# A change to a kernel

A Trainium2 kernel in Tile for eight cores. Each change is traced through the code before it is run; then its result is given, and at the end why.

## The inputs

From the reference program:

~~~python
kernel_name = 'mk_flamingo_gated_d1_seqx_r4_5f0d0f'
~~~

The reference program's inputs, by name, type and shape, before any split over the cores:

~~~text
x: bfloat16 [32, 112, 256]
ctx_1024: bfloat16 [32, 375, 256]
fside_Bx16_0: bfloat16 [32, 16]
g_xattn: bfloat16 [1]
g_ffn: bfloat16 [1]
L0_xattn_ln1_w: bfloat16 [256]
L0_xattn_ln1_b: bfloat16 [256]
L0_xattn_ln2_w: bfloat16 [256]
L0_xattn_ln2_b: bfloat16 [256]
L0_xattn_Wq: bfloat16 [256, 1024]
L0_xattn_Wkv: bfloat16 [256, 2048]
L0_xattn_Wout: bfloat16 [1024, 256]
L0_ffn_w1: bfloat16 [1024, 256]
L0_ffn_b1: bfloat16 [1024]
L0_ffn_w2: bfloat16 [256, 1024]
L0_ffn_b2: bfloat16 [256]
~~~

## The kernel

This version passes the check below.

~~~python
import concourse.bass as bass
import concourse.tile as tile
from concourse import mybir
from concourse.masks import make_identity
CORES = ("core_a", "core_b", "hbm")
BF = mybir.dt.bfloat16
F16 = mybir.dt.float16
F32 = mybir.dt.float32
AF = mybir.ActivationFunctionType
OP = mybir.AluOpType
AX = mybir.AxisListType
NB = 4
S = 112
L = 375
D = 256
H = 16
DH = 64
F = 1024
EPS = 1e-5
MAGIC = 1536.0
GPAD = 8 * S + 16
NWARM = 15
def input_shard_spec():
    return {
        "x": (CORES, None, None),
        "ctx_1024": (CORES, None, None),
        "fside_Bx16_0": (CORES, None),
        "L0_ffn_w1": (CORES, None),
        "L0_ffn_w2": (None, CORES),
    }
def kernel(tc: tile.TileContext, ins: dict, outs: list) -> None:
    nc = tc.nc
    x, ctx, fs = ins["x"], ins["ctx_1024"], ins["fside_Bx16_0"]
    Wq, Wkv, Wout = ins["L0_xattn_Wq"], ins["L0_xattn_Wkv"], ins["L0_xattn_Wout"]
    w1, w2 = ins["L0_ffn_w1"], ins["L0_ffn_w2"]
    out = outs[0]
    V, A, G, PE = nc.vector, nc.scalar, nc.gpsimd, nc.tensor
    with (
        tc.tile_pool(name="cst", bufs=1) as cst,
        tc.tile_pool(name="wk", bufs=2) as wk,
        tc.tile_pool(name="sm", bufs=4) as sm,
        tc.tile_pool(name="pq", bufs=2, space=bass.MemoryType.PSUM) as pq,
        tc.tile_pool(name="pg", bufs=4, space=bass.MemoryType.PSUM) as pg,
    ):
        cx = cst.tile([128, 12, D], BF, name="cx")
        cflat = ctx[:, :, :].rearrange("b l d -> (b l) d")
        xs = cst.tile([S, NB, D], BF, name="xs")
        wkv = cst.tile([128, 2, 2 * H * DH], BF, name="wkv")
        wq = cst.tile([128, 2, H * DH], BF, name="wq")
        w1l = cst.tile([128, D], BF, name="w1l")
        w2l = cst.tile([128, 2, 128], BF, name="w2l")
        wo = cst.tile([128, 8, D], BF, name="wo")
        prm = cst.tile([4, 128], BF, name="prm")
        prm2 = cst.tile([4, 128], BF, name="prm2")
        fsb = cst.tile([128, NB, H], BF, name="fsb")
        gts = cst.tile([128, 2], BF, name="gts")
        b1z = cst.tile([128, F], BF, name="b1z")
        G.memset(b1z[:], 0.0)
        b2b = cst.tile([128, D], BF, name="b2b")
        def load_ctx(g):
            hi = min(3, (1500 - g * 384) // 128)
            nc.sync.dma_start(
                out=cx[:, 3 * g:3 * g + hi, :],
                in_=cflat[g * 384:g * 384 + hi * 128, :].rearrange("(t p) d -> p t d", p=128),
            )
        def load_prm(i):
            nm = ["L0_xattn_ln1_w", "L0_xattn_ln1_b", "L0_xattn_ln2_w", "L0_xattn_ln2_b"][i]
            nc.sync.dma_start(out=(prm, prm2)[i // 2][2 * (i % 2):2 * (i % 2) + 2, :], in_=ins[nm][:].rearrange("(k p) -> k p", p=128))
        load_ctx(0)
        nc.scalar.dma_start(out=wkv[:, :, 0:1024], in_=Wkv[:, 0:1024].rearrange("(k p) n -> p k n", p=128))
        nc.sync.dma_start(out=xs[:], in_=x[:, :, :].rearrange("b s d -> s b d"))
        nc.scalar.dma_start(out=wq[:], in_=Wq[:, :].rearrange("(k p) n -> p k n", p=128))
        for i in range(4):
            load_prm(i)
        nc.sync.dma_start(out=fsb[:].rearrange("p b h -> p (b h)"), in_=fs[:, :].rearrange("b h -> (b h)").partition_broadcast(128))
        nc.scalar.dma_start(out=wkv[:, :, 1024:2048], in_=Wkv[:, 1024:2048].rearrange("(k p) n -> p k n", p=128))
        load_ctx(1)
        nc.sync.dma_start(out=gts[:, 0:1], in_=ins["g_xattn"][:].partition_broadcast(128))
        nc.sync.dma_start(out=gts[:, 1:2], in_=ins["g_ffn"][:].partition_broadcast(128))
        load_ctx(2)
        load_ctx(3)
        nc.sync.dma_start(out=cx[0:92, 11, :], in_=cflat[1408:1500, :])
        nc.sync.dma_start(out=wo[:], in_=Wout[:, :].rearrange("(k p) n -> p k n", p=128))
        nc.sync.dma_start(out=w1l[:], in_=w1[:, :])
        nc.sync.dma_start(out=w2l[:], in_=w2[:, :].rearrange("(k p) n -> p k n", p=128))
        nc.sync.dma_start(out=b1z[0:2, :], in_=ins["L0_ffn_b1"][:].partition_broadcast(2))
        nc.sync.dma_start(out=b2b[:], in_=ins["L0_ffn_b2"][:].partition_broadcast(128))
        pre = cst.tile([128, 1], F32, name="pre")
        V.memset(pre[:], 0.0)
        A.activation(pre[:], pre[:], AF.Exp)
        idb = cst.tile([128, 128], BF, name="idb")
        warm = cst.tile([128, 512], BF, name="warm")
        V.memset(warm[:], 0.0)
        wps2 = pq.tile([128, 2, 512], F32, name="wps", tag="qk")
        wps = wps2[:, 0, :]
        for i in range(NWARM):
            PE.matmul(wps, warm[:, 0:128], warm[:], start=True, stop=True)
        make_identity(nc, idb[:])
        mgc = cst.tile([128, 1], F32, name="mgc")
        V.memset(mgc[:], MAGIC)
        idh = cst.tile([128, 128], F16, name="idh")
        G.tensor_copy(idh[:], idb[:])
        ones = cst.tile([128, 128], F32, name="ones")
        V.memset(ones[:], 1.0)
        mhalf = cst.tile([128, 8], F32, name="mhalf")
        V.memset(mhalf[:], -0.5)
        pT = [[cst.tile([128, 3, GPAD], BF, name=f"pT{i}{g}") for g in range(2)] for i in range(NB)]
        vt = [cst.tile([128, 3, H, DH + 1], BF, name=f"vt{b}") for b in range(NB)]
        tg = cst.tile([128, 2], F32, name="tg")
        znT = cst.tile([128, 2, 1536], BF, name="znT")
        V.memset(znT[:, :, 1500:1536], 0.0)
        def rpow(dst, src, n):
            G.tensor_tensor(out=dst, in0=src, in1=mhalf[0:src.shape[0], 0:n], op=OP.pow)
        mvc = cst.tile([128, 12, 2], F32, name="mvc")
        rc = cst.tile([128, 12], F32, name="rc")
        zc = cx
        def ctx_stats(g):
            for t in range(3 * g, 3 * g + 3):
                n = 92 if t == 11 else 128
                st = sm.tile([128, 6], F32, name="stc")
                V.bn_stats(st[0:n, :], cx[0:n, t, :])
                V.bn_aggr(mvc[0:n, t, :], st[0:n, :])
            parts = [(3 * g, 3, 128)] if g < 3 else [(9, 2, 128), (11, 1, 92)]
            for (t0, nt, n) in parts:
                vv = sm.tile([128, 3], F32, name="vv")
                if g == 0:
                    V.tensor_scalar(vv[0:n, 0:nt], mvc[0:n, t0:t0 + nt, 1], EPS, None, op0=OP.add)
                else:
                    G.tensor_scalar(vv[0:n, 0:nt], mvc[0:n, t0:t0 + nt, 1], 1.0, EPS, op0=OP.mult, op1=OP.add)
                rpow(rc[0:n, t0:t0 + nt], vv[0:n, 0:nt], nt)
            yield
            for (t0, nt, n) in parts:
                if g:
                    nm = sm.tile([128, 3], F32, name="nm")
                    G.tensor_scalar(nm[0:n, 0:nt], mvc[0:n, t0:t0 + nt, 0], -1.0, 0.0, op0=OP.mult, op1=OP.add)
                    G.tensor_tensor(out=nm[0:n, 0:nt], in0=nm[0:n, 0:nt], in1=rc[0:n, t0:t0 + nt], op=OP.mult)
                for t in range(t0, t0 + nt):
                    if g == 0:
                        V.tensor_scalar(zc[0:n, t, :], cx[0:n, t, :], mvc[0:n, t, 0:1], rc[0:n, t:t + 1], op0=OP.subtract, op1=OP.mult)
                    else:
                        G.tensor_scalar(zc[0:n, t, :], cx[0:n, t, :], rc[0:n, t:t + 1], nm[0:n, t - t0:t - t0 + 1], op0=OP.mult, op1=OP.add)
        def ctx_T(g):
            for k in range(2):
                tp = pg.tile([128, 384], BF, name="tp", tag="g")
                w = 0
                for j in range(3):
                    t = 3 * g + j
                    n = 92 if t == 11 else 128
                    PE.transpose(tp[:, w:w + n], zc[0:n, t, k * 128:(k + 1) * 128], idb[0:n, 0:n])
                    w += n
                if g == 0 and k == 1:
                    A.activation(znT[:, k, 0:w], tp[:, 0:w], AF.Identity, scale=prc[:, k:k + 1], bias=prc[:, 2 + k:3 + k])
                else:
                    V.tensor_scalar(znT[:, k, g * 384:g * 384 + w], tp[:, 0:w], prc[:, k:k + 1], prc[:, 2 + k:3 + k], op0=OP.mult, op1=OP.add)
                yield
        prc = cst.tile([128, 8], F32, name="prc")
        def params(i):
            pp = wps2[:, 1, 8 * i:8 * i + 2].bitcast(BF)
            PE.transpose(pp, (prm, prm2)[i][:], idb[0:4, 0:4])
            V.tensor_copy(prc[:, 4 * i:4 * i + 4], pp)
        mvx = cst.tile([S, NB, 2], F32, name="mvx")
        zx = cst.tile([S, NB, D], BF, name="zx")
        zxT = cst.tile([128, 2, NB * S], BF, name="zxT")
        def xln():
            st6 = sm.tile([S, NB, 6], F32, name="st6")
            for b in range(2):
                V.bn_stats(st6[:, b, :], xs[:, b, :])
            yield
            for b in range(2, NB):
                V.bn_stats(st6[:, b, :], xs[:, b, :])
            for b in range(NB):
                V.bn_aggr(mvx[:, b, :], st6[:, b, :])
            ve = sm.tile([S, NB], F32, name="ve")
            V.tensor_scalar(ve[:], mvx[:, :, 1], 1.0 + EPS, EPS * EPS, op0=OP.mult, op1=OP.add)
            r2 = sm.tile([S, NB], F32, name="r2")
            rpow(r2[:], ve[:], NB)
            yield
            for b in range(NB):
                V.tensor_scalar(zx[:, b, :], xs[:, b, :], mvx[:, b, 0:1], r2[:, b:b + 1], op0=OP.subtract, op1=OP.mult)
                if b % 2:
                    yield
        qsh = cst.tile([128, 8, NB], F32, name="qsh")
        qsc = cst.tile([128, 8, NB], F32, name="qsc")
        def qparams():
            for half in range(2):
                sl = slice(half * 64, half * 64 + 64)
                V.tensor_copy(qsh[sl, :, :], fsb[sl, :, half::2].rearrange("p b t -> p t b"))
            V.tensor_scalar(qsc[:], qsh[:], 1.0, None, op0=OP.add)
        qT = cst.tile([128, 8, NB * S], BF, name="qT")
        qf = [cst.tile([128, 8, S], F32, name=f"qf{i}") for i in range(1)]
        def xT():
            for k in range(2):
                tp = pg.tile([128, NB * S], BF, name="tp", tag="g")
                for b in range(NB):
                    PE.transpose(tp[:, b * S:(b + 1) * S], zx[:, b, k * 128:(k + 1) * 128], idb[0:S, 0:S])
                V.tensor_scalar(zxT[:, k, :], tp[:], prc[:, 4 + k:5 + k], prc[:, 6 + k:7 + k], op0=OP.mult, op1=OP.add)
                yield
        def qproj(b):
            bank = [pg.tile([128, 512], F32, name="psq", tag="g")[:] for _ in range(2)]
            for m in range(8):
                for k in range(2):
                    PE.matmul(bank[m // 4][:, (m % 4) * S:(m % 4 + 1) * S], wq[:, k, m * 128:(m + 1) * 128],
                              zxT[:, k, b * S:(b + 1) * S], start=(k == 0), stop=(k == 1))
            if b == 0:
                for m in range(8):
                    qo, pi = qT[:, m, b * S:(b + 1) * S], bank[m // 4][:, (m % 4) * S:(m % 4 + 1) * S]
                    if m >= 4:
                        V.tensor_scalar(qo, pi, qsc[:, m, b:b + 1], qsh[:, m, b:b + 1], op0=OP.mult, op1=OP.add)
                    else:
                        A.activation(qo, pi, AF.Identity, scale=qsc[:, m, b:b + 1], bias=qsh[:, m, b:b + 1])
            else:
                f = qf[0]
                for a in range(2):
                    V.tensor_tensor(out=f[:, 4 * a:4 * a + 4, :], in0=bank[a][:, 0:4 * S].rearrange("p (m q) -> p m q", q=S),
                                    in1=qsc[:, 4 * a:4 * a + 4, b:b + 1].to_broadcast([128, 4, S]), op=OP.mult)
                G.tensor_tensor(out=qT[:, :, b * S:(b + 1) * S], in0=f[:], in1=qsh[:, :, b:b + 1].to_broadcast([128, 8, S]), op=OP.add)
            yield
        kT = [cst.tile([128, 8, 378], BF, name=f"kT{b}") for b in range(3)]
        kT.append(kT[0])
        def kproj(b):
            for m in range(8):
                ps = pg.tile([128, 378], F32, name="psk", tag="g")
                for k in range(2):
                    PE.matmul(ps[:], wkv[:, k, m * 128:(m + 1) * 128], znT[:, k, b * L:b * L + 378], start=(k == 0), stop=(k == 1))
                if m % 4 if b else m % 2:
                    V.tensor_copy(kT[b][:, m, :], ps[:])
                else:
                    A.copy(kT[b][:, m, :], ps[:])
                yield
        def vproj(b):
            for t in range(3):
                for n in range(2):
                    ps = pg.tile([128, 512], F32, name="psv", tag="g")
                    for k in range(2):
                        PE.matmul(ps[:], znT[:, k, b * L + 125 * t:b * L + 125 * t + 128],
                                  wkv[:, k, 1024 + n * 512:1024 + (n + 1) * 512], start=(k == 0), stop=(k == 1))
                    src = ps[:].rearrange("p (h d) -> p h d", d=DH)
                    if t == 2 or b > 0 and n:
                        A.copy(vt[b][:, t, 8 * n:8 * n + 8, 0:DH], src)
                    else:
                        V.tensor_copy(vt[b][:, t, 8 * n:8 * n + 8, 0:DH], src)
                    yield
        x1 = cst.tile([S, NB, D], F32, name="x1")
        last_exp = []
        def qk_exp(b):
            P = pT[b]
            for g in range(2):
                for t in range(3):
                    qk = pq.tile([128, 2, 512], F32, name="qk", tag="qk")
                    for j in range(4):
                        m = 4 * g + j
                        for par in range(2):
                            sl = slice(par * 64, par * 64 + 64)
                            PE.matmul(qk[:, par, j * S:(j + 1) * S], kT[b][sl, m, 125 * t:125 * t + 128],
                                      qT[sl, m, b * S:(b + 1) * S], start=True, stop=True)
                    e = A.activation(
                        P[g][0:125, t, 0:8 * S].rearrange("p (j r q) -> p r j q", r=2, q=S),
                        qk[0:125, :, 0:4 * S].rearrange("p r (j q) -> p r j q", q=S),
                        AF.Exp, scale=0.125)
                    last_exp[:] = [e]
                    yield
        rsall = cst.tile([S, NB, H], F32, name="rsall")
        def av_out(b):
            P = pT[b]
            at = wk.tile([S, H, DH], BF, name="at")
            for g in range(2):
                av = pq.tile([128, 2, 512], F32, name="av", tag="qk")
                for i in range(8):
                    for t in range(3):
                        PE.matmul(av[:, i // 4, (i % 4) * 65:(i % 4) * 65 + 65], P[g][0:125, t, i * S:i * S + 128],
                                  vt[b][0:125, t, 8 * g + i, :], start=(t == 0), stop=(t == 2))
                    if i == 3:
                        yield
                a4 = av[0:S, :, 0:260].rearrange("p a (h d) -> p a h d", d=DH + 1)
                rs = rsall[:, b, 8 * g:8 * g + 8].rearrange("p (a h u) -> p a h u", a=2, u=1)
                V.reciprocal(rs, a4[:, :, :, DH:DH + 1])
                V.tensor_tensor(out=at[:, 8 * g:8 * g + 8, :].rearrange("p (a h) d -> p a h d", a=2), in0=a4[:, :, :, 0:DH],
                                in1=rs.to_broadcast([S, 2, 4, DH]), op=OP.mult)
                yield
            tp = pg.tile([128, 8 * S], BF, name="tpa", tag="g")
            for m in range(8):
                PE.transpose(tp[:, m * S:(m + 1) * S], at[:, 2 * m:2 * m + 2, :].rearrange("p h d -> p (h d)"), idb[0:S, 0:S])
            aT = wk.tile([128, 8 * S], BF, name="aT")
            V.tensor_copy(aT[:], tp[:])
            yield
            po = pg.tile([S, D], F32, name="po", tag="g")
            for m in range(8):
                PE.matmul(po[:], aT[:, m * S:(m + 1) * S], wo[:, m, :], start=(m == 0), stop=(m == 7))
            V.scalar_tensor_tensor(out=x1[:, b, :], in0=po[:], scalar=tg[0:S, 0:1], in1=xs[:, b, :], op0=OP.mult, op1=OP.add)
            yield
        wall = cst.tile([128, 8, 512], BF, name="wall")
        wsall = cst.tile([128, 8, 2], F32, name="wsall")
        ws = cst.tile([128, 2], F32, name="ws")
        wloc = cst.tile([128, 512], BF, name="wloc")
        wdq = cst.tile([128, 2], F32, name="wdq")
        wsc = cst.tile([128, 2], F32, name="wsc")
        wcf = cst.tile([128, 3], F32, name="wcf")
        junk = cst.tile([128, F], BF, name="junk")
        def wabs():
            A.activation(junk[:, 0:D], w1l[:], AF.Abs, accum_out=ws[:, 0:1])
            A.activation(junk[:, 0:D], w2l[:].rearrange("p k f -> p (k f)"), AF.Abs, accum_out=ws[:, 1:2])
            gather(wsall[:], ws[:], 4)
            yield
        def wquant():
            red = sm.tile([128, 2], F32, name="red")
            V.tensor_reduce(red[:], wsall[:].rearrange("p r i -> p i r"), axis=AX.X, op=OP.add)
            pt = pg.tile([128, 2], F32, name="pt", tag="g")
            PE.matmul(pt[:], ones[:], red[:], start=True, stop=True)
            V.tensor_scalar(wdq[:], pt[:], 1.0 / (D * F), 1e-5, op0=OP.mult, op1=OP.max)
            V.reciprocal(wsc[:], wdq[:])
            wh = cst.tile([128, 512], F16, name="wh")
            V.tensor_scalar(wh[:, 0:D], w1l[:], wsc[:, 0:1], MAGIC, op0=OP.mult, op1=OP.add)
            V.tensor_scalar(wh[:, D:2 * D], w2l[:].rearrange("p k f -> p (k f)"), wsc[:, 1:2], MAGIC, op0=OP.mult, op1=OP.add)
            V.tensor_scalar(wh[:], wh[:], MAGIC - 1.0, MAGIC + 1.0, op0=OP.max, op1=OP.min)
            yield
            tp = pg.tile([128, 512], F16, name="tpw", tag="g")
            for k in range(4):
                PE.transpose(tp[:, k * 128:(k + 1) * 128], wh[:, k * 128:(k + 1) * 128], idh[:])
            V.tensor_scalar(wloc[:], tp[:], MAGIC, None, op0=OP.subtract)
            gather(wall[:], wloc[:], 5)
            V.tensor_scalar(wcf[:, 0:1], wsc[:, 0:1], 127.0, None, op0=OP.mult)
            V.tensor_scalar(wcf[:, 1:2], wdq[:, 0:1], 1.0 / 127.0, None, op0=OP.mult)
            V.tensor_scalar(wcf[:, 2:3], wdq[:, 1:2], 1.0 / 127.0, tg[:, 1:2], op0=OP.mult, op1=OP.mult)
            yield
        oloc = [cst.tile([S, D], BF, name=f"oloc{b}") for b in range(NB)]
        tb2 = cst.tile([128, D], F32, name="tb2")
        icT = [cst.tile([128, S], BF, name=f"icT{i}") for i in range(2)]
        for i in range(2):
            G.memset(icT[i][:], 0.0)
        def ffn(b):
            st = sm.tile([S, 6], F32, name="fst")
            mv = sm.tile([S, 2], F32, name="fmv")
            V.bn_stats(st[:], x1[:, b, :])
            V.bn_aggr(mv[:], st[:])
            c = sm.tile([S, 8], F32, name="fc")
            G.tensor_scalar(c[:, 0:1], mv[:, 1:2], 1.0 + EPS, EPS * EPS, op0=OP.mult, op1=OP.add)
            rpow(c[:, 3:4], c[:, 0:1], 1)
            xc = wk.tile([S, D], F32, name="xc")
            V.tensor_scalar(xc[:], x1[:, b, :], mv[:, 0:1], None, op0=OP.subtract)
            V.tensor_reduce(c[:, 4:5], xc[:], axis=AX.X, op=OP.max, apply_absolute_value=True)
            yield
            V.tensor_scalar(c[:, 4:5], c[:, 4:5], c[:, 3:4], 1e-5, op0=OP.mult, op1=OP.max)
            V.reciprocal(c[:, 5:6], c[:, 4:5])
            V.tensor_scalar(c[:, 6:7], c[:, 5:6], 127.0, c[:, 3:4], op0=OP.mult, op1=OP.mult)
            icb = sm.tile([S, 2], BF, name="icb")
            G.tensor_tensor(out=c[:, 2:3], in0=c[:, 5:6], in1=wcf[0:S, 0:1], op=OP.mult)
            G.tensor_tensor(out=icb[:, 0:1], in0=c[:, 5:6], in1=wcf[0:S, 0:1], op=OP.mult)
            G.tensor_tensor(out=icb[:, 1:2], in0=c[:, 2:3], in1=icb[:, 0:1], op=OP.subtract)
            G.tensor_tensor(out=c[:, 7:8], in0=c[:, 4:5], in1=wcf[0:S, 1:2], op=OP.mult)
            xqh = wk.tile([S, D], F16, name="xqh")
            V.tensor_scalar(xqh[:], xc[:], c[:, 6:7], MAGIC, op0=OP.mult, op1=OP.add)
            yield
            tp = pg.tile([128, 3 * S], F16, name="tpx", tag="g")
            for k in range(2):
                PE.transpose(tp[:, k * S:(k + 1) * S], xqh[:, k * 128:(k + 1) * 128], idh[0:S, 0:S])
            tpb = tp[0:2, 2 * S:3 * S].bitcast(BF)
            PE.transpose(tpb, icb[:], idb[0:S, 0:S])
            xqT = wk.tile([128, 2 * S], BF, name="xqT")
            V.tensor_scalar(xqT[:], tp[:, 0:2 * S], MAGIC + 127.0, MAGIC, op0=OP.min, op1=OP.subtract)
            A.copy(icT[b % 2][0:2, :], tpb)
            yield
            h = wk.tile([S, F], F32, name="h")
            d = sm.tile([S, 8], F32, name="fd")
            ps = pq.tile([S, F], F32, name="ps1", tag="qk")
            for n in range(2):
                po = ps[:, n * 512:(n + 1) * 512]
                for k in range(2):
                    PE.matmul(po, xqT[:, k * S:(k + 1) * S], wall[:, 4 * n:4 * n + 4, k * 128:(k + 1) * 128], start=(k == 0), stop=False)
                PE.matmul(po, icT[b % 2][:], b1z[:, n * 512:(n + 1) * 512], start=False, stop=True)
            ge = A.activation(h[:], ps[:], AF.Gelu, scale=c[:, 7:8])
            tc.add_manual_dep(ge.ins, last_exp[0].ins.name,
                              mybir.DependencyInfo(mybir.DependencyClass.NoSync, mybir.DependencyReason.DATA), reason="one table switch")
            A.activation(junk[0:S, :], h[:], AF.Square, accum_out=d[:, 0:1])
            V.tensor_reduce(d[:, 1:2], h[:], axis=AX.X, op=OP.max, apply_absolute_value=True)
            yield
            G.tensor_scalar(d[:, 0:1], d[:, 0:1], 1.0 / F, EPS, op0=OP.mult, op1=OP.add)
            rpow(d[:, 2:3], d[:, 0:1], 1)
            yield
            V.tensor_scalar(d[:, 3:4], d[:, 1:2], d[:, 2:3], 1e-5, op0=OP.mult, op1=OP.max)
            V.reciprocal(d[:, 4:5], d[:, 3:4])
            V.tensor_scalar(d[:, 5:6], d[:, 4:5], 127.0, d[:, 2:3], op0=OP.mult, op1=OP.mult)
            hqh = wk.tile([S, F], F16, name="hqh")
            if b == NB - 1:
                V.tensor_scalar(hqh[:], h[:], d[:, 5:6], MAGIC, op0=OP.mult, op1=OP.add)
            else:
                A.activation(hqh[:], h[:], AF.Identity, scale=d[:, 5:6], bias=mgc[0:S, :])
            G.tensor_tensor(out=d[:, 6:7], in0=d[:, 3:4], in1=wcf[0:S, 2:3], op=OP.mult)
            xb = wk.tile([S, D], F32, name="xb")
            G.tensor_tensor(out=xb[:], in0=x1[:, b, :], in1=tb2[0:S, :], op=OP.add)
            yield
            tp = pg.tile([128, 8 * S], F16, name="tph", tag="g")
            for m in range(8):
                PE.transpose(tp[:, m * S:(m + 1) * S], hqh[:, m * 128:(m + 1) * 128], idh[0:S, 0:S])
            hqT = wk.tile([128, 8 * S], BF, name="hqT")
            V.tensor_scalar(hqT[:], tp[:], MAGIC + 127.0, MAGIC, op0=OP.min, op1=OP.subtract)
            yield
            po = pg.tile([S, D], F32, name="po2", tag="g")
            for m in range(8):
                PE.matmul(po[:], hqT[:, m * S:(m + 1) * S], wall[:, m, 256:512], start=(m == 0), stop=(m == 7))
            V.scalar_tensor_tensor(out=oloc[b][:], in0=po[:], scalar=d[:, 6:7], in1=xb[:], op0=OP.mult, op1=OP.add)
            yield
        def chain(*gens):
            for g in gens:
                yield from g
        def merge(main, fill, n):
            acc = 0.0
            for _ in main:
                acc += n
                while acc >= 1.0:
                    acc -= 1.0
                    next(fill, None)
            for _ in fill:
                pass
        def run(*gens):
            for g in gens:
                for _ in g:
                    pass
        every = cst.tile([S, NB, 8, D], BF, name="every")
        with tc.collective(replica_groups=[list(range(8))], shared_outs=[every[:], wall[:], wsall[:]], sems=NB + 2) as cc:
            def gather(dst, src, k):
                inc = cc.remote_dma_broadcast_einops(dst, src, remote_sem=cc.sems[k], repeat="R p f -> S p R f")
                cc.wait_inc(cc.sems[k], inc, acquire=[dst])
            def send(b):
                gather(every[:, b], oloc[b][:], b)
                nc.sync.dma_start(out=out[:, :, :].rearrange("(r b) s d -> b s r d", b=NB)[b], in_=every[:, b])
            ET = mybir.EngineType
            with tc.manual_schedule(engines={ET.PE, ET.Activation, ET.DVE}):
                c0 = ctx_stats(0)
                next(c0)
                xg = xln()
                next(xg)
                run(c0)
                next(xg)
                c0t = ctx_T(0)
                params(0)
                next(c0t)
                run(c0t)
                for i in range(4):
                    PE.matmul(wps, warm[:, 0:128], warm[:], start=True, stop=True)
                params(1)
                run(xg)
                kg = kproj(0)
                next(kg), next(kg), next(kg), next(kg)
                xt = xT()
                next(xt)
                run(xt)
                qparams()
                run(kg)
                run(qproj(0))
                c1 = ctx_stats(1)
                next(c1)
                run(c1)
                for b in range(NB):
                    G.memset(vt[b][:, :, :, DH:DH + 1], 1.0)
                for i in range(NB):
                    for g in range(2):
                        G.memset(pT[i][g][:, :, 8 * S:GPAD], 0.0)
                q0 = qk_exp(0)
                next(q0), next(q0)
                A.activation(tg[:], gts[:], AF.Tanh)
                run(wabs())
            merge(q0, chain(vproj(0), qproj(1), ctx_T(1), ctx_stats(2), kproj(1), ctx_T(2)), 20 / 4)
            merge(qk_exp(1), chain(kproj(2), qproj(2), ctx_stats(3), ctx_T(3)), 13 / 6)
            merge(qk_exp(2), chain(kproj(3), qproj(3), wquant()), 11 / 6)
            V.tensor_scalar(tb2[:], b2b[:], tg[:, 1:2], None, op0=OP.mult)
            merge(qk_exp(3), chain(av_out(0), vproj(1)), 12 / 6)
            def va(b, v=True):
                if v:
                    yield from vproj(b)
                yield from av_out(b)
            merge(va(1, False), ffn(0), 4 / 6)
            send(0)
            merge(va(2), ffn(1), 9 / 12)
            send(1)
            merge(va(3), ffn(2), 8 / 12)
            send(2)
            run(ffn(3))
            send(3)
~~~

## The check

Each version is built for the chip and then run in the instruction-level simulator with its race detector on. The run must end, and the outputs must be finite and agree with the reference within bounds. A version can fail by a data race, a semaphore race, a deadlock, NaN or inf, wrong values, a read of memory that it has not written, or a refusal by the build. The simulator fills memory that was never written with NaN and refuses most reads of bytes that still belong to an earlier tile. Tile gives a tile its slot at its first write; tiles of one tag take their slots in the order in which the code first writes them, while other ready work may be reordered; a deadlock over slots is found when the kernel is built.

## Change 1, to the kernel above

~~~diff
--- before.py
+++ after.py
@@ -123,19 +123,19 @@
             parts = [(3 * g, 3, 128)] if g < 3 else [(9, 2, 128), (11, 1, 92)]
             for (t0, nt, n) in parts:
                 vv = sm.tile([128, 3], F32, name="vv")
-                if g == 0:
+                if g <= 1:
                     V.tensor_scalar(vv[0:n, 0:nt], mvc[0:n, t0:t0 + nt, 1], EPS, None, op0=OP.add)
                 else:
                     G.tensor_scalar(vv[0:n, 0:nt], mvc[0:n, t0:t0 + nt, 1], 1.0, EPS, op0=OP.mult, op1=OP.add)
                 rpow(rc[0:n, t0:t0 + nt], vv[0:n, 0:nt], nt)
             yield
             for (t0, nt, n) in parts:
-                if g:
+                if g > 1:
                     nm = sm.tile([128, 3], F32, name="nm")
                     G.tensor_scalar(nm[0:n, 0:nt], mvc[0:n, t0:t0 + nt, 0], -1.0, 0.0, op0=OP.mult, op1=OP.add)
                     G.tensor_tensor(out=nm[0:n, 0:nt], in0=nm[0:n, 0:nt], in1=rc[0:n, t0:t0 + nt], op=OP.mult)
                 for t in range(t0, t0 + nt):
-                    if g == 0:
+                    if g <= 1:
                         V.tensor_scalar(zc[0:n, t, :], cx[0:n, t, :], mvc[0:n, t, 0:1], rc[0:n, t:t + 1], op0=OP.subtract, op1=OP.mult)
                     else:
                         G.tensor_scalar(zc[0:n, t, :], cx[0:n, t, :], rc[0:n, t:t + 1], nm[0:n, t - t0:t - t0 + 1], op0=OP.mult, op1=OP.add)
@@ -235,7 +235,7 @@
                         PE.matmul(ps[:], znT[:, k, b * L + 125 * t:b * L + 125 * t + 128],
                                   wkv[:, k, 1024 + n * 512:1024 + (n + 1) * 512], start=(k == 0), stop=(k == 1))
                     src = ps[:].rearrange("p (h d) -> p h d", d=DH)
-                    if t == 2 or b > 0 and n:
+                    if (2 * t + n not in (0, 1)) if b == 0 else (2 * t + n not in (1, 3)):
                         A.copy(vt[b][:, t, 8 * n:8 * n + 8, 0:DH], src)
                     else:
                         V.tensor_copy(vt[b][:, t, 8 * n:8 * n + 8, 0:DH], src)
@@ -263,25 +263,23 @@
         def av_out(b):
             P = pT[b]
             at = wk.tile([S, H, DH], BF, name="at")
-            for g in range(2):
-                av = pq.tile([128, 2, 512], F32, name="av", tag="qk")
-                for i in range(8):
+            for h0, nh in ((0, 6), (6, 5), (11, 5)):
+                av = pg.tile([128, 6, DH + 1], F32, name="av", tag="g")
+                for i in range(nh):
+                    h = h0 + i
                     for t in range(3):
-                        PE.matmul(av[:, i // 4, (i % 4) * 65:(i % 4) * 65 + 65], P[g][0:125, t, i * S:i * S + 128],
-                                  vt[b][0:125, t, 8 * g + i, :], start=(t == 0), stop=(t == 2))
-                    if i == 3:
-                        yield
-                a4 = av[0:S, :, 0:260].rearrange("p a (h d) -> p a h d", d=DH + 1)
-                rs = rsall[:, b, 8 * g:8 * g + 8].rearrange("p (a h u) -> p a h u", a=2, u=1)
-                V.reciprocal(rs, a4[:, :, :, DH:DH + 1])
-                V.tensor_tensor(out=at[:, 8 * g:8 * g + 8, :].rearrange("p (a h) d -> p a h d", a=2), in0=a4[:, :, :, 0:DH],
-                                in1=rs.to_broadcast([S, 2, 4, DH]), op=OP.mult)
+                        PE.matmul(av[:, i, :], P[h // 8][0:125, t, (h % 8) * S:(h % 8) * S + 128],
+                                  vt[b][0:125, t, h, :], start=(t == 0), stop=(t == 2))
+                rs = rsall[:, b, h0:h0 + nh].unsqueeze(2)
+                V.reciprocal(rs, av[0:S, 0:nh, DH:DH + 1])
+                V.tensor_tensor(out=at[:, h0:h0 + nh, :], in0=av[0:S, 0:nh, 0:DH],
+                                in1=rs.to_broadcast([S, nh, DH]), op=OP.mult)
                 yield
             tp = pg.tile([128, 8 * S], BF, name="tpa", tag="g")
             for m in range(8):
                 PE.transpose(tp[:, m * S:(m + 1) * S], at[:, 2 * m:2 * m + 2, :].rearrange("p h d -> p (h d)"), idb[0:S, 0:S])
             aT = wk.tile([128, 8 * S], BF, name="aT")
-            V.tensor_copy(aT[:], tp[:])
+            A.copy(aT[:], tp[:])
             yield
             po = pg.tile([S, D], F32, name="po", tag="g")
             for m in range(8):
@@ -371,8 +369,8 @@
             tc.add_manual_dep(ge.ins, last_exp[0].ins.name,
                               mybir.DependencyInfo(mybir.DependencyClass.NoSync, mybir.DependencyReason.DATA), reason="one table switch")
             A.activation(junk[0:S, :], h[:], AF.Square, accum_out=d[:, 0:1])
+            yield
             V.tensor_reduce(d[:, 1:2], h[:], axis=AX.X, op=OP.max, apply_absolute_value=True)
-            yield
             G.tensor_scalar(d[:, 0:1], d[:, 0:1], 1.0 / F, EPS, op0=OP.mult, op1=OP.add)
             rpow(d[:, 2:3], d[:, 0:1], 1)
             yield
@@ -447,32 +445,61 @@
                 qparams()
                 run(kg)
                 run(qproj(0))
-                c1 = ctx_stats(1)
-                next(c1)
-                run(c1)
                 for b in range(NB):
                     G.memset(vt[b][:, :, :, DH:DH + 1], 1.0)
                 for i in range(NB):
                     for g in range(2):
                         G.memset(pT[i][g][:, :, 8 * S:GPAD], 0.0)
-                q0 = qk_exp(0)
-                next(q0), next(q0)
+                def go(g, n=1):
+                    for _ in range(n):
+                        next(g, None)
+                q = [qk_exp(b) for b in range(NB)]
+                k = [kg] + [kproj(b) for b in range(1, NB)]
+                v = [vproj(b) for b in range(NB)]
+                a = [av_out(b) for b in range(NB)]
+                f = [ffn(b) for b in range(NB)]
+                cs = [ctx_stats(g) for g in range(1, 4)]
+                go(cs[0])
+                go(q[0], 2)
+                run(qproj(1))
+                run(cs[0])
+                go(v[0]), go(q[0]), go(v[0]), go(q[0]), go(v[0])
+                ct = ctx_T(1)
+                go(ct), go(v[0]), run(ct)
                 A.activation(tg[:], gts[:], AF.Tanh)
                 run(wabs())
-            merge(q0, chain(vproj(0), qproj(1), ctx_T(1), ctx_stats(2), kproj(1), ctx_T(2)), 20 / 4)
-            merge(qk_exp(1), chain(kproj(2), qproj(2), ctx_stats(3), ctx_T(3)), 13 / 6)
-            merge(qk_exp(2), chain(kproj(3), qproj(3), wquant()), 11 / 6)
-            V.tensor_scalar(tb2[:], b2b[:], tg[:, 1:2], None, op0=OP.mult)
-            merge(qk_exp(3), chain(av_out(0), vproj(1)), 12 / 6)
-            def va(b, v=True):
-                if v:
-                    yield from vproj(b)
-                yield from av_out(b)
-            merge(va(1, False), ffn(0), 4 / 6)
-            send(0)
-            merge(va(2), ffn(1), 9 / 12)
-            send(1)
-            merge(va(3), ffn(2), 8 / 12)
-            send(2)
-            run(ffn(3))
-            send(3)
+                go(q[0])
+                go(cs[1])
+                go(k[1], 2)
+                go(v[0]), go(q[0])
+                go(cs[2])
+                go(k[1], 2)
+                run(v[0])
+                run(cs[1]), run(cs[2])
+                merge(chain(q[1], q[2], q[3]), chain(k[1], ctx_T(2), qproj(2), k[2], ctx_T(3), qproj(3), k[3], wquant()), 1.9)
+                V.tensor_scalar(tb2[:], b2b[:], tg[:, 1:2], None, op0=OP.mult)
+                for b in range(-1, NB):
+                    A1 = a[b + 1] if b + 1 < NB else iter(())
+                    V2 = v[b + 2] if b + 2 < NB else iter(())
+                    F0 = f[b] if b >= 0 else iter(())
+                    Fm = f[b - 1] if b >= 1 else iter(())
+                    F1 = f[b + 1] if b + 1 < NB else iter(())
+                    go(A1, 2)
+                    go(Fm)
+                    go(A1)
+                    go(V2, 2)
+                    go(A1)
+                    go(V2, 2)
+                    run(A1)
+                    go(Fm)
+                    go(F0)
+                    go(F1)
+                    go(F0)
+                    run(Fm)
+                    if b >= 1:
+                        send(b - 1)
+                    go(F1)
+                    run(V2)
+                    go(F0)
+                run(f[3])
+                send(3)
~~~

### Trace

1. Hunks in diff order.
 - `ctx_stats`: group 1 moves from G to V (`vv`, `zc`), and its `nm` tile goes.
 - `vproj`: the A/V choice for evicting into `vt` changes.
 - `av_out`: `av` moves from `pq`/"qk" to `pg`/"g" as [128, 6, 65] F32, in three head groups. `aT` is now copied by A.
 - `ffn`: one yield moves ahead of the max over `h`.
 - Main: everything is now inside `manual_schedule` for PE, Activation and DVE, in a new generator order. The four `send` calls are kept.

2. Does group 1 on V change the values? `V.tensor_scalar(vv..., EPS, None, op0=OP.add)` gives var+EPS, as G's mult by 1.0 and add of EPS did. Then (cx-mean)*rc replaces cx*rc + (-mean*rc), which agrees up to rounding. `rc` comes from `rpow` on G before the second half of the generator. The group 0 form is used unchanged, with parts (3, 3, 128), so no partial rows arise.

3. `vproj` engines. For b=0, indices 2t+n of 0 and 1 go to V and the rest to A. For other b, 1 and 3 go to V. Each (t, n) is still written exactly once over 8n..8n+8, columns 0..63. Column 64 comes from the G memset, which stands earlier in the code than any `av_out`.

4. `av` in PSUM: 6*65*4 = 1560 bytes, under the 2048-byte bank. Groups (0,6), (6,5), (11,5) cover heads 0..15 once. `P[h // 8]` with column (h%8)*112 matches the exp layout `(j r q)`, where local head is 2j+r. The last slice ends at 7*112+128 = 912 = GPAD, and columns 896..911 are memset by G. Rows 0:125 are written by exp.

 Do the starts in one bank damage earlier heads? Per the Trainium skill, a first matmul clears bits over the bank but not data. Each head's t=0,1,2 finishes before the next head starts, so no open sum loses its bits.

5. `rs` has shape [S, nh, 1] through `unsqueeze(2)`, and the reciprocal input `av[0:S, 0:nh, DH:DH + 1]` matches. The product has one PSUM input and one SBUF input, so the limit of one PSUM tensor per VectorE instruction holds. Output `at[:, h0:h0+nh, :]` is [112, nh, 64]. The printed lines do not use `unsqueeze` elsewhere; whether the AP offers it is left open, at a small risk. A reading bf16 PSUM for `aT` into SBUF is legal.

6. Is each projected operand ready in code order before its use? Before the merge, `q[0]` gets 2+1+1+1+1 = 6 steps, which completes it. `v[0]` gets three, one, one, then `run`, giving 6. `ctx_T(1)` follows `run(cs[0])`, and `k[1]` follows `ctx_T(1)`; it reads columns 375..752, inside groups 0 and 1 (0..767). `qproj(1)` ran early, after `xT` and `qparams`. `k[1]` enters the merge with m=0..3 done.

7. Merge at 1.9 fills per main step. Fill numbering: k1 1-4, ctx_T(2) 5-6, qproj(2) 7, k2 8-15, ctx_T(3) 16-17, qproj(3) 18, k3 19-26, wquant 27-28.
 - Main 1 (q1, m 0-3) needs nothing more. Main 4 (m 4-7) needs fill 4; floor(5.7)=5.
 - Main 7 (q2) needs fill 11; floor(11.4)=11. Main 10 needs 15; floor(17.1)=17.
 - Main 13 (q3) needs fill 22; floor(22.8)=22. Main 16 needs 26; floor(28.5)=28.
 None of these totals lies near an integer, so rounding in `acc` does not matter. The margin at mains 7 and 13 is exactly zero but sufficient.

8. `kT.append(kT[0])`: does k3 overwrite keys still wanted? `q[0]` ended before the merge, so its reads precede k3's writes in code, and Tile tracks that WAR. `qf[0]` is likewise shared and tracked between V's writes and G's read. k2 reads columns 750..1127 (groups 1, 2) after fill 6; k3 reads 1125..1502 after fill 17, with 1500..1535 memset.

9. Tail loop, ffn steps Y1..Y8.
 - b=-1: a0 in full with v1 interleaved, f0 Y1 Y2, v1 finished.
 - b=0: a1, v2, f0 Y3, f1 Y1, f0 Y4, f1 Y2, f0 Y5.
 - b=1: a2 with f0 Y6 and Y7 inside, f1 Y3, f2 Y1, f1 Y4, f0 Y8, `send(0)`, f2 Y2, f1 Y5.
 - b=2: the same one on, with a3 and `send(1)`.
 - b=3: f2 Y6 Y7, f3 Y3 Y4, f2 Y8, `send(2)`, f3 Y5. Then f3 Y6-8 and `send(3)`.
 Each f_b starts after `run(A1)` wrote `x1[:, b]`. `wall`, `wcf` and `tb2` precede f0. All eight steps run for every b.

10. Could slots deadlock? Every "g" tile is allocated and evicted inside one generator step, `qproj` holding two at most against 4. "qk" now carries `wps`, `qk`, `ps1`, each consumed in its own step once `params(1)` is past. In `wk` (2 slots), `xc` lives Y1-Y2 and `h` Y4-Y6; f1 Y4 follows f0 Y6, so one `h` is live. `xb` lives Y6-Y8, and f1 Y6 comes after f0 Y8. In `sm` (4 slots), `fd` has two live and `fc` two. No tile waits on a release later in the fixed order.

11. `icT[b % 2]`: f2's write at Y3 follows f0's read at Y4. Gelu's manual dependency points to the last exp of q3, earlier on Activation, so it closes no cycle. `d[:, 0:1]` is still written by Square before G reads it, and `d[:, 1:2]` before Y6.

12. The sends now lie inside the manual schedule. `wabs` already gathered there, and each send keeps its own `cc.sems[b]` with `acquire=[dst]`; the order of sends is equal on all cores. Which engine `wait_inc` uses is left out. Names `q`, `k`, `v`, `a`, `f` do not capture anything in the nested functions, whose uses are locals.

13. Weighing: no fault found on the printed lines. The riskiest new access is q2 and q3 reading `kT` half written, closed by `merge(..., 1.9)` with fills 11 and 22 arriving exactly in time; next is `av` in one bank, closed by 1560 bytes and sequential groups. Residual doubt lies with `unsqueeze` and the sends under the manual schedule. The forecast is a pass.

Verdict before the run: it passes the check (chance of passing: 87 in 100).

### Result

The version passed the check.

## Why change 1 passed

A near version read memory that it had not written, or went out of bounds:

~~~text
concourse.bass_interp.WorkerFailure: Worker process crashed during simulation: 3 (exit code 1), 5 (exit code 1), 7 (exit code 1)
Worker 3 raised RuntimeError: Attempt to read data for sbuf tensor kT2_205 (id: 52) accessed memory that's uninitialized
(The other workers' errors are in this exception's `raised`, and on stderr.)
~~~

From that version to this one:

~~~diff
--- before.py
+++ after.py
@@ -477,5 +477,5 @@
                 run(v[0])
                 run(cs[1]), run(cs[2])
-                merge(chain(q[1], q[2], q[3]), chain(k[1], ctx_T(2), qproj(2), k[2], ctx_T(3), qproj(3), k[3], wquant()), 11 / 6)
+                merge(chain(q[1], q[2], q[3]), chain(k[1], ctx_T(2), qproj(2), k[2], ctx_T(3), qproj(3), k[3], wquant()), 1.9)
                 V.tensor_scalar(tb2[:], b2b[:], tg[:, 1:2], None, op0=OP.mult)
                 for b in range(-1, NB):
~~~

The tightest place is the single merge, where `next(fill, None)` is paced by `acc += n` and the `qk_exp` steps read `kT` tiles that fill steps write. The chain's fills are numbered 1-4 for the rest of `k[1]`, 5-6 `ctx_T(2)`, 7 `qproj(2)`, and 8-15 `k[2]`. The first step of `q[2]` is main step 7 and reads `kT[2]` at m 0..3, so fill 11 must be done.

With `1.9`, six main steps give 11.4, so 11 fills are done. The first step of `q[3]` needs fill 22, and twelve steps give 22.8. These are the two places with no spare fill. The second-half reads need 15 and 26 and get 17 and 28.

With `11 / 6` the exact total after six steps is 11. In double arithmetic, though, `acc` after the sixth addition is just under 2.0, so `while acc >= 1.0` runs once, and only 10 fills are done. `kT[2]` at m 3 is then unwritten when main step 7 is traced. This matches the message: "kT2_205" accessed memory "that's uninitialized".

The deciding rule comes from the code and the message. The read is traced before its write, so no dependency on that write exists for Tile to keep. Nothing here was run on a chip.

The trace in hindsight. The forecast was right. Step 7 decided it: it numbered the fills correctly and found 11 and 22 arriving with no fill to spare, which is the place the near version broke.

Step 9 is false in "a2 with f0 Y6 and Y7 inside": the second `go(Fm)` stands after `run(A1)`, so only Y6 is inside a2. Nothing depends on it.

Step 5 left `unsqueeze` open, and step 12 left open the sends inside the manual schedule; the pass settles both for the build and the simulator. Step 12's left-out point is a settled fact: `wait_inc` by default executes nothing and makes later accesses of the `acquire` buffers wait.

To carry over. When producer and consumer generators are interleaved by a fractional rate, count the fills done before each consumer's first read, and compute the accumulator in floating point where the exact total is a whole number.
